# A change to a kernel

A Trainium2 kernel in raw Bass. Each change is traced through the code before it is run; then its result is given, and at the end why.

## The inputs

The reference program's inputs, by name, type and shape:

~~~text
x: float32 [64, 128, 256]
adj: int32 [64, 128, 128]
L0_gnn_ln1_g: float32 [256]
L0_gnn_ln1_b: float32 [256]
L0_gnn_ln2_g: float32 [256]
L0_gnn_ln2_b: float32 [256]
L0_gnn_wq: float32 [256, 256]
L0_gnn_bq: float32 [256]
L0_gnn_wk: float32 [256, 256]
L0_gnn_bk: float32 [256]
L0_gnn_wv: float32 [256, 256]
L0_gnn_bv: float32 [256]
L0_gnn_wo: float32 [256, 256]
L0_gnn_bo: float32 [256]
L0_gnn_w1: float32 [256, 1024]
L0_gnn_b1: float32 [1024]
L0_gnn_w2: float32 [1024, 256]
L0_gnn_b2: float32 [256]
L1_gnn_Wq: float32 [256, 256]
L1_gnn_Wk: float32 [256, 256]
L1_gnn_Wv: float32 [256, 256]
L1_gnn_Wo: float32 [256, 256]
L1_gnn_bo: float32 [256]
L1_gnn_gamma: float32 [256]
L1_gnn_beta: float32 [256]
~~~

## The kernel

This version passes the check below. Parts that the changes do not touch are left out, as marked.

~~~python
import concourse.bass as bass
from concourse import mybir
from contextlib import ExitStack
GRAPHS, NODES, D = 64, 128, 256
HEADS = 8
HD = D // HEADS
HIDDEN = 4 * D
PER = 4
GROUPS = GRAPHS // PER
TOK = PER * NODES
KT = D // 128
HT = HIDDEN // 128
HPT = 128 // HD
EPS = 1e-5
SCALE0 = 1.0 / float(HD) ** 0.5
SCALE1 = 1.0 / float(D) ** 0.5
MASKED = -1.0e30
CONSTS = 4
SPLIT = {n: i + 1 for i, n in enumerate(("wk", "wq", "wv", "wo", "w1", "w2", "qk1", "vo1"))}
ALL = slice(None)
LN_STEPS = 14
def build(nc, x, adj, ln1_g, ln1_b, ln2_g, ln2_b, wq, bq, wk, bk, wv, bv, wo, bo, w1, b1, w2, b2,
          wq1, wk1, wv1, wo1, bo1, gamma, beta, out):
    f32, f32r, i32 = mybir.dt.float32, mybir.dt.float32r, mybir.dt.int32
    ALU, ACT, AX = mybir.AluOpType, mybir.ActivationFunctionType, mybir.AxisListType
    x_v = x.rearrange("(g b) n d -> g n b d", b=PER)
    adj_v = adj.rearrange("(g b) q k -> g q b k", b=PER)
    out_v = out.rearrange("(g b) n d -> g n b d", b=PER)
    with ExitStack() as ctx:
        def sb(name, shape, dt=f32):
            return ctx.enter_context(nc.sbuf_tensor(name, shape, dt))
        def sem(name):
            return ctx.enter_context(nc.semaphore(name))
        def parts(name, shape):
            return sb(name + "_hi", shape, f32r), sb(name + "_lo", shape, f32r)
        wq_p, wk_p, wv_p, wo_p = (parts(n, [128, KT, D]) for n in ("wq", "wk", "wv", "wo"))
        w1_p = parts("w1", [128, KT, HIDDEN])
        w2_p = parts("w2", [128, HT, D])
        qk1_p = parts("qk1", [128, KT, D])
        vo1_p = parts("vo1", [128, KT, D])
        cols = {n: sb(n + "_c", [128, KT]) for n in ("ln1_g", "ln1_b", "ln2_g", "ln2_b", "bq", "bk", "bv")}
        b1_c = sb("b1_c", [128, HT])
        ln1_gs = sb("ln1_gs", [128, KT])
        bv_cols = sb("bv_cols", [128, KT, 128])
# ... lines 45 to 58 left out
        v_one = sb("v_one", [128, PER, HEADS, HD + 1])
        p_s = sb("p_s", [128, 2, HEADS, NODES])
        neg_max = sb("neg_max", [128, 2, HEADS])
        pT = sb("pT", [128, 2, HEADS, NODES])
        rsum = sb("rsum", [128, 2, HEADS])
        attn = sb("attn", [128, 2, D])
# ... lines 65 to 69 left out
        h_f = sb("h_f", [128, 2, TOK])
        hT = parts("hT", [128, HT, TOK])
        x2 = sb("x2", [128, PER, D])
        x2_bo = sb("x2_bo", [128, PER, D])
        p1 = sb("p1", [128, PER, NODES])
        neg_max1 = sb("neg_max1", [128, PER])
        sum1 = sb("sum1", [128, PER])
        rsum1 = sb("rsum1", [128, PER])
        y = sb("y", [128, PER, D])
        outs = sb("outs", [128, PER, D])
        x2T = [part[:, 0:KT, :] for part in hT]
        nxT = [part[:, KT:2 * KT, :] for part in hT]
        x2T_f = p_s[:, 0, :, :].rearrange("p h n -> p (h n)").rearrange("p (t n) -> p t n", t=KT)
        tT = p_s[:, 1, :, :].rearrange("p h n -> p (h n)").rearrange("p (t n) -> p t n", t=KT)
        vo = pT[:, 0, :, :].rearrange("p h n -> p (h n)").rearrange("p (b d) -> p b d", b=PER)
        p1T = pT[:, 1, 0:PER, :]
        raw = {"wk": x1[:, 0:KT, :], "wq": x1[:, KT:2 * KT, :]}
        raw["wv"], raw["wo"] = (h_f[:, i, :].rearrange("p (t n) -> p t n", t=KT) for i in range(2))
        raw["w1"] = p_s[:, :, :, :].rearrange("p a h n -> p (a h n)").rearrange("p (t n) -> p t n", t=KT)
        raw["w2"] = pT[:, :, :, :].rearrange("p a h n -> p (a h n)").rearrange("p (t n) -> p t n", t=HT)
        raw["wq1"], raw["wk1"] = x2[:, 0:KT, :], x2[:, KT:2 * KT, :]
        raw["wv1"], raw["wo1"] = y[:, 0:KT, :], y[:, KT:2 * KT, :]
        l1_T = {"wq1": outs[:, 0:KT, :], "wk1": outs[:, KT:2 * KT, :], "wv1": x2_bo[:, 0:KT, :]}
        lns = {n: dict(stats=sb(f"stats{n}", [128, PER, 6]), mv=sb(f"mv{n}", [128, PER, 2]),
                       ve=sb(f"ve{n}", [128, PER]), rstd=sb(f"rstd{n}", [128, PER]),
                       shift=sb(f"shift{n}", [128, PER])) for n in (1, 2, 3)}
        bank = [ctx.enter_context(nc.psum_tensor(f"bank{i}", [128, 512], f32)) for i in range(8)]
        w_load = {n: sem(f"{n}_load") for n in ("wk", "wq", "wv", "wo", "w1", "w2", "l1")}
        ln1_load, col_load, row_load = sem("ln1_load"), sem("col_load"), sem("row_load")
        x_load = sem("x_load")
        adj_load = sem("adj_load")
        out_store = sem("out_store")
        consts = sem("consts")
        k_zero = sem("k_zero")
        act_hi, dve_lo = sem("act_hi"), sem("dve_lo")
        pe_shift, dve_shift = sem("pe_shift"), sem("dve_shift")
        pe_l1, dve_l1 = sem("pe_l1"), sem("dve_l1")
        stand_dve, stand_pool = sem("stand_dve"), sem("stand_pool")
        pe_nxT = sem("pe_nxT")
        pe_k, pe_q, pe_v = sem("pe_k"), sem("pe_q"), sem("pe_v")
        pe_s, pe_pT, pe_av = sem("pe_s"), sem("pe_pT"), sem("pe_av")
        pe_attnT, pe_wo = sem("pe_attnT"), sem("pe_wo")
        pe_n2T = sem("pe_n2T")
        pe_up = sem("pe_up")
        pe_down = sem("pe_down")
        pe_x2T = sem("pe_x2T")
        pe_t, pe_vo = sem("pe_t"), sem("pe_vo")
        pe_s1, pe_p1T = sem("pe_s1"), sem("pe_p1T")
        pe_av1 = sem("pe_av1")
        act_nxT, act_k = sem("act_nxT"), sem("act_k")
        act_v = sem("act_v")
        act_q = sem("act_q")
        act_p = sem("act_p")
        act_pT, act_attnT = sem("act_pT"), sem("act_attnT")
# ... lines 124 to 133 left out
        dve_n2T = sem("dve_n2T")
        dve_h_hi, dve_h = sem("dve_h_hi"), sem("dve_h")
        dve_x2 = sem("dve_x2")
        dve_x2T_hi, dve_x2T = sem("dve_x2T_hi"), sem("dve_x2T")
        dve_t, dve_vo = sem("dve_t"), sem("dve_vo")
        dve_s1 = sem("dve_s1")
        dve_p1T, dve_r1 = sem("dve_p1T"), sem("dve_r1")
        dve_y = sem("dve_y")
        ln_pool = {n: sem(f"ln{n}_pool") for n in (1, 2, 3)}
        pool_adj = sem("pool_adj")
        pool_bias = sem("pool_bias")
        pool_pen1 = sem("pool_pen1")
        pool_xbo, pool_x1b, pool_x2b = sem("pool_xbo"), sem("pool_x1b"), sem("pool_x2b")
        pool_out = sem("pool_out")
        weight_loads = [("w1", raw["w1"], w1), ("wo", raw["wo"], wo), ("w2", raw["w2"], w2),
                        ("l1", raw["wq1"], wq1), ("l1", raw["wk1"], wk1), ("l1", raw["wv1"], wv1), ("l1", raw["wo1"], wo1)]
        ln1_loads = [(cols["ln1_g"], ln1_g), (cols["ln1_b"], ln1_b)]
        col_loads = [(cols["bk"], bk), (cols["bq"], bq), (cols["bv"], bv), (cols["ln2_g"], ln2_g),
                     (cols["ln2_b"], ln2_b), (b1_c, b1)]
        row_loads = [(rows["bo"], bo), (rows["b2"], b2), (rows["bo1"], bo1), (rows["gamma"], gamma),
                     (rows["beta"], beta)]
        LN1_ALL, COLS_ALL, ROWS_ALL = 16 * len(ln1_loads), 16 * len(col_loads), 16 * len(row_loads)
        L1_ALL = 16 * 4
        block = ctx.enter_context(nc.Block())
        @block.sync
        def _(sp):
            def load_x(g):
                sp.wait_ge(ln_dve[1], LN_STEPS * g)
                sp.wait_ge(pool_xbo, g)
                sp.dma_start(xs[:, :, :], x_v[g]).then_inc(x_load, 16)
            def load_adj(g):
                sp.wait_ge(pool_adj, g)
                sp.dma_start(adj_i[:, :, :], adj_v[g]).then_inc(adj_load, 16)
            def load_weight(n, dst, src):
                sp.dma_start(dst, src.rearrange("(t p) n -> p t n", p=128)).then_inc(w_load[n], 16)
            def store(g):
                sp.wait_ge(pool_out, 2 * g + 2)
                sp.dma_start(out_v[g], outs[:, :, :]).then_inc(out_store, 16)
            load_x(0)
            for n, src in (("wk", wk), ("wq", wq), ("wv", wv)):
                load_weight(n, raw[n], src)
            load_adj(0)
            for n, dst, src in weight_loads:
                load_weight(n, dst, src)
            for dst, src in row_loads:
# ... lines 179 to 191 left out
        def _(pe):
            mm, tr = nc.tensor.matmul, nc.tensor.transpose
            def mm3(out, a, b, first=True, last=True):
                (a_hi, a_lo), (b_hi, b_lo) = a, b
                mm(out, a_hi, b_hi, start=first, stop=False)
                mm(out, a_hi, b_lo, start=False, stop=False)
                return mm(out, a_lo, b_hi, start=False, stop=last)
            def both(p, *index):
                return [part[index] for part in p]
            def shift_columns(dst, w, b, cols_out):
                for m in range(cols_out):
                    for t in range(KT):
                        last = mm(dst[:, m:m + 1], w[:, t, 128 * m:128 * m + 128], b[:, t:t + 1],
                                  start=(t == 0), stop=(t == KT - 1))
                return last
            def shifts_kq():
                pe.wait_ge(ln1_load, LN1_ALL)
                for i, n in enumerate(("wk", "wq")):
                    pe.wait_ge(w_load[n], 16)
                    last = shift_columns(bank[6][:, KT * i:KT * i + KT], raw[n], cols["ln1_b"], KT)
                last.then_inc(pe_shift, 1)
            def shifts_v_up():
                pe.wait_ge(w_load["wv"], 16)
                shift_columns(bank[7][:, 0:KT], raw["wv"], cols["ln1_b"], KT).then_inc(pe_shift, 1)
                pe.wait_ge(dve_shift, 3)
                pe.wait_ge(w_load["w1"], 16)
                pe.wait_ge(col_load, COLS_ALL)
                shift_columns(bank[6], raw["w1"], cols["ln2_b"], HT).then_inc(pe_shift, 1)
                pe.wait_ge(dve_shift, 6)
                pe.wait_ge(w_load["wo"], 16)
                for t in range(KT):
                    last = mm(bank[7][:, 0:D], bv_cols[:, t, :], raw["wo"][:, t, :], start=(t == 0), stop=(t == KT - 1))
                last.then_inc(pe_shift, 1)
            def l1_transpose(i):
                pe.wait_ge(w_load["l1"], L1_ALL)
                if i < 2:
                    pe.wait_ge(dve_shift, 8)
                else:
                    pe.wait_ge(dve_l1, 1)
                for c in range(KT):
                    for r in range(KT):
                        last = tr(bank[7 - i % 2][:, D * c + 128 * r:D * c + 128 * r + 128],
                                  raw[("wq1", "wk1", "wv1")[i]][:, r, 128 * c:128 * c + 128], ident[:, :])
                last.then_inc(pe_l1, 1)
            def l1_product(k):
                pe.wait_ge(dve_l1, 2 + k)
                n, rhs = (("wq1", l1_T["wk1"]), ("wv1", raw["wo1"]))[k]
                for m in range(KT):
                    for c in range(KT):
                        last = mm(bank[6 + k][:, D * m:D * m + D], l1_T[n][:, c, 128 * m:128 * m + 128],
                                  rhs[:, c, :], start=(c == 0), stop=(c == KT - 1))
                last.then_inc(pe_l1, 1)
            def layer1_weights(step):
                if step == 0:
                    l1_transpose(0)
                    l1_transpose(1)
                if step == 1:
                    l1_transpose(2)
                if step == 2:
                    l1_product(0)
                    l1_product(1)
            def nodes(b):
                return slice(128 * b, 128 * b + 128)
            def norm_transpose(g):
                pe.wait_ge(ln_dve[1], LN_STEPS * g + LN_STEPS)
                pe.wait_ge(act_pT, 4 * g)
                pe.wait_ge(dve_pT, 4 * g)
                for t in range(KT):
                    for b in range(PER):
                        last = tr(bank[2 + t][:, nodes(b)], nx[:, b, 128 * t:128 * t + 128], ident[:, :])
                last.then_inc(pe_nxT, 1)
            def project_k(g, m):
                pe.wait_ge(dve_nxT, 2 * g + 2)
                for t in range(KT):
                    last = mm3(bank[2 + m][:, :], both(wk_p, ALL, t, nodes(m)), both(nxT, ALL, t),
                               t == 0, t == KT - 1)
                last.then_inc(pe_k, 1)
            def project_q(g):
                pe.wait_ge(dve_s, 4 * g)
                for m in range(KT):
                    for t in range(KT):
                        last = mm3(bank[m][:, :], both(wq_p, ALL, t, nodes(m)), both(nxT, ALL, t),
                                   t == 0, t == KT - 1)
                    last.then_inc(pe_q, 1)
            def project_v(g):
                pe.wait_ge(dve_attn, 4 * g)
                pe.wait_ge(dve_x1, 4 * g)
                for half in range(2):
                    for b in (2 * half, 2 * half + 1):
                        for t in range(KT):
                            last = mm3(bank[4 + half][:, D * (b % 2):D * (b % 2) + D],
                                       both(nxT, ALL, t, nodes(b)), both(wv_p, ALL, t), t == 0, t == KT - 1)
                    last.then_inc(pe_v, 1)
            def scores(g, b):
                if b == 0:
                    pe.wait_ge(act_q, 2 * g + 2)
                    pe.wait_ge(act_k, 4 * g + 4)
                    pe.wait_ge(dve_k, 4 * g + 4)
                else:
                    pe.wait_ge(dve_s, 4 * g + b)
                for t in range(KT):
                    last = mm(bank[t][:, :], qT[:, t, nodes(b)], k_diag[:, t, :, nodes(b)], start=True, stop=True)
                last.then_inc(pe_s, 1)
            def p_transpose(g, b):
                pe.wait_ge(act_p, 4 * g + b + 1)
                if b > 0:
                    pe.wait_ge(act_pT, 4 * g + b)
                    pe.wait_ge(dve_pT, 4 * g + b)
                for h in range(HEADS):
                    last = tr(bank[2 + h // HPT][:, nodes(h % HPT)], p_s[:, b % 2, h, :], ident[:, :])
                last.then_inc(pe_pT, 1)
            def attend(g, b):
                pe.wait_ge(act_pT, 4 * g + b + 1)
                pe.wait_ge(dve_pT, 4 * g + b + 1)
                pe.wait_ge(act_v, 2 * g + 2)
                pe.wait_ge(dve_attn, 4 * g + b)
                for h in range(HEADS):
                    last = mm(bank[4][:, (HD + 1) * h:(HD + 1) * (h + 1)], pT[:, b % 2, h, :],
                              v_one[:, b, h, :], start=True, stop=True)
                last.then_inc(pe_av, 1)
            def attn_transpose(g, b):
                pe.wait_ge(dve_attn, 4 * g + b + 1)
                pe.wait_ge(dve_x1, 4 * g + b)
                for t in range(KT):
                    last = tr(bank[5][:, nodes(t)], attn[:, b % 2, 128 * t:128 * t + 128], ident[:, :])
                last.then_inc(pe_attnT, 1)
            def out_project(g, b):
                pe.wait_ge(dve_attnT, 4 * g + b + 1)
                for t in range(KT):
                    last = mm3(bank[5][:, 0:D], both(attnT, ALL, b % 2, t), both(wo_p, ALL, t), t == 0, t == KT - 1)
                last.then_inc(pe_wo, 1)
            def n2_transpose(g):
                pe.wait_ge(ln_dve[2], LN_STEPS * g + LN_STEPS)
                pe.wait_ge(dve_y, 4 * g)
                for t in range(KT):
                    for b in range(PER):
                        last = tr(bank[6 + t][:, nodes(b)], n2[:, b, 128 * t:128 * t + 128], ident[:, :])
                last.then_inc(pe_n2T, 1)
            def mlp_up(g, j):
                if j == 0:
                    pe.wait_ge(dve_n2T, 2 * g + 2)
                elif j >= 2:
                    pe.wait_ge(act_h, HT * g + j - 1)
                for t in range(KT):
                    last = mm3(bank[6 + j % 2][:, :], both(w1_p, ALL, t, nodes(j)), both(n2T, ALL, t),
                               t == 0, t == KT - 1)
                last.then_inc(pe_up, 1)
            def mlp_down(g, b):
                pe.wait_ge(act_h, HT * g + HT)
                if b >= 2:
                    pe.wait_ge(dve_x2, 4 * g + b - 1)
                for j in range(HT):
                    if b == 0:
                        pe.wait_ge(dve_h, HT * g + j + 1)
                    last = mm3(bank[6 + b % 2][:, 0:D], both(hT, ALL, j, nodes(b)), both(w2_p, ALL, j),
                               j == 0, j == HT - 1)
                last.then_inc(pe_down, 1)
            def x2_transpose(g):
                pe.wait_ge(dve_x2, 4 * g + 4)
                for t in range(KT):
                    for b in range(PER):
                        last = tr(bank[6 + t][:, nodes(b)], x2[:, b, 128 * t:128 * t + 128], ident[:, :])
                last.then_inc(pe_x2T, 1)
            def t_project(g):
                pe.wait_ge(dve_x2T, 2 * g + 2)
                for m in range(KT):
                    for t in range(KT):
                        last = mm3(bank[6 + m][:, :], both(qk1_p, ALL, t, nodes(m)), both(x2T, ALL, t),
                                   t == 0, t == KT - 1)
                    last.then_inc(pe_t, 1)
            def scores1(g):
                pe.wait_ge(act_t, g + 1)
                pe.wait_ge(dve_t, g + 1)
                for b in range(PER):
                    for t in range(KT):
                        last = mm(bank[6][:, nodes(b)], tT[:, t, nodes(b)], x2T_f[:, t, nodes(b)],
                                  start=(t == 0), stop=(t == KT - 1))
                last.then_inc(pe_s1, 1)
            def vo_project(g, half):
                if half == 1:
                    pe.wait_ge(dve_s1, g + 1)
                for b in (2 * half, 2 * half + 1):
                    for t in range(KT):
                        last = mm3(bank[7 - half][:, D * (b % 2):D * (b % 2) + D], both(x2T, ALL, t, nodes(b)),
                                   both(vo1_p, ALL, t), t == 0, t == KT - 1)
                last.then_inc(pe_vo, 1)
            def p1_transpose(g):
                pe.wait_ge(act_p1, 4 * g + 4)
                pe.wait_ge(act_vo, g + 1)
                for b in range(PER):
                    last = tr(bank[7][:, nodes(b)], p1[:, b, :], ident[:, :])
                last.then_inc(pe_p1T, 1)
# ... lines 384 to 391 left out
            def turn(gp, ga, gb):
                P, A, B = gp is not None, ga is not None, gb is not None
                if B:
                    for j in range(HT):
                        mlp_up(gb, j)
                for k in range(PER + 1):
                    if A and k < PER:
                        scores(ga, k)
                    if A and k >= 1:
                        p_transpose(ga, k - 1)
                    if A and k >= 2:
                        attn_transpose(ga, k - 2)
                    if B and k < PER:
                        mlp_down(gb, k)
                    if B and k == PER:
                        x2_transpose(gb)
                    if A and not B:
                        layer1_weights(k)
                    if A and k >= 1:
                        attend(ga, k - 1)
                    if A and k >= 2:
                        out_project(ga, k - 2)
                if P:
                    norm_transpose(gp)
                if B:
                    t_project(gb)
                if A:
                    attn_transpose(ga, PER - 1)
                if P:
                    project_k(gp, 0)
                if B:
                    scores1(gb)
                if A:
                    out_project(ga, PER - 1)
                if B:
                    vo_project(gb, 0)
                    vo_project(gb, 1)
                    p1_transpose(gb)
                if P:
                    project_k(gp, 1)
                if B:
                    attend1(gb)
                if P:
                    project_q(gp)
                if A:
                    n2_transpose(ga)
                if P:
                    project_v(gp)
            shifts_kq()
            pe.wait_ge(consts, CONSTS)
            norm_transpose(0)
            for m in range(KT):
                pe.wait_ge(dve_lo, SPLIT["wk"])
                project_k(0, m)
            pe.wait_ge(dve_lo, SPLIT["wq"])
            project_q(0)
            pe.wait_ge(dve_lo, SPLIT["wv"])
            project_v(0)
            shifts_v_up()
            turn(1, 0, None)
            turn(2, 1, 0)
            with pe.Fori(2, GROUPS - 1) as g:
                turn(g + 1, g, g - 1)
            turn(None, GROUPS - 1, GROUPS - 2)
            turn(None, None, GROUPS - 1)
        @block.scalar
        def _(act):
            run = nc.scalar.activation
            for loads, loaded in ((ln1_loads, ln1_load), (col_loads, col_load)):
                for dst, src in loads:
                    with nc.allow_non_contiguous_dma(reason="a bias vector onto partitions"):
                        act.dma_start(dst[:, :], src.rearrange("(t p) -> p t", p=128)).then_inc(loaded, 16)
            def identity(dst, src, **kw):
                return run(dst, src, ACT.Identity, **kw)
            def high(n, w, gain=None):
                act.wait_ge(w_load[n], 16)
                if gain is None:
                    last = run(w[0][:, :, :], raw[n], ACT.Copy)
                else:
                    for t in range(KT):
                        last = run(w[0][:, t, :], raw[n][:, t, :], ACT.Copy, scale=gain[:, t:t + 1])
                last.then_inc(act_hi, 1)
            def layer1_weights(step):
                if step == 2:
                    for k, (w, scale) in enumerate(((qk1_p, SCALE1), (vo1_p, 1.0))):
                        act.wait_ge(pe_l1, 4 + k)
                        run(w[0][:, :, :], bank[6 + k][:, :].rearrange("p (m d) -> p m d", m=KT), ACT.Copy,
                            scale=scale).then_inc(act_hi, 1)
            def nxT_copy(g):
                act.wait_ge(pe_nxT, g + 1)
                for t in range(KT):
                    identity(nxT[0][:, t, :], bank[2 + t][:, :]).then_inc(act_nxT, 1)
            def k_copy(g):
                act.wait_ge(pe_k, 2 * g + 1)
                act.wait_ge(pe_s, 4 * g)
                for r in range(HPT):
                    s = slice(HD * r, HD * r + HD)
                    run(k_diag[s, 0, r, :], bank[2][s, :], ACT.Identity, bias=cols["bk"][s, 0:1]).then_inc(act_k, 1)
            def q_copy(g):
                for t in range(KT):
                    act.wait_ge(pe_q, 2 * g + t + 1)
                    run(qT[:, t, :], bank[t][:, :], ACT.Identity, bias=cols["bq"][:, t:t + 1]).then_inc(act_q, 1)
            def v_copy(g):
                act.wait_ge(pe_av, 4 * g)
                for half in range(2):
                    act.wait_ge(pe_v, 2 * g + half + 1)
                    identity(v_one[:, 2 * half:2 * half + 2, :, 0:HD],
                             bank[4 + half][:, :].rearrange("p (b h d) -> p b h d", b=2, h=HEADS)).then_inc(act_v, 1)
            def exps(g, b):
                act.wait_ge(dve_s, 4 * g + b + 1)
                for h in range(HEADS):
                    last = run(p_s[:, b % 2, h, :], p_s[:, b % 2, h, :], ACT.Exp, scale=-1.0,
                               bias=neg_max[:, b % 2, h:h + 1])
                last.then_inc(act_p, 1)
            def pT_copy(g, b):
                act.wait_ge(pe_pT, 4 * g + b + 1)
                act.wait_ge(pe_av, 4 * g + max(b - 1, 0))
                run(pT[:, b % 2, 0:HPT, :], bank[2][:, :].rearrange("p (h n) -> p h n", h=HPT),
                    ACT.Identity).then_inc(act_pT, 1)
            def attnT_copy(g, b):
                act.wait_ge(pe_attnT, 4 * g + b + 1)
                act.wait_ge(pe_wo, 4 * g + max(b - 1, 0))
                run(attnT[0][:, b % 2, :, :], bank[5][:, 0:D].rearrange("p (t n) -> p t n", t=KT),
                    ACT.Identity).then_inc(act_attnT, 1)
            def n2T_copy(g):
                act.wait_ge(pe_n2T, g + 1)
                for t in range(KT):
                    identity(n2T[0][:, t, :], bank[6 + t][:, :]).then_inc(act_n2T, 1)
            def gelu(g, j):
                act.wait_ge(pe_up, HT * g + j + 1)
                act.wait_ge(dve_h, HT * g + max(j - 1, 0))
                run(h_f[:, j % 2, :], bank[6 + j % 2][:, :], ACT.Gelu, bias=b1_c[:, j:j + 1]).then_inc(act_h, 1)
            def x2T_copy(g):
                act.wait_ge(pe_x2T, g + 1)
                for t in range(KT):
                    identity(x2T_f[:, t, :], bank[6 + t][:, :]).then_inc(act_x2T, 1)
            def t_copy(g):
                act.wait_ge(pe_t, 2 * g + 1)
                run(tT[:, 0, :], bank[6][:, :], ACT.Identity).then_inc(act_t, 1)
            def exps1(g):
                act.wait_ge(dve_s1, g + 1)
                act.wait_ge(dve_r1, g)
                for b in range(PER):
                    run(p1[:, b, :], p1[:, b, :], ACT.Exp, scale=-1.0, bias=neg_max1[:, b:b + 1],
                        accum_out=sum1[:, b:b + 1]).then_inc(act_p1, 1)
            def vo_copy(g):
                act.wait_ge(pe_vo, 2 * g + 1)
                run(vo[:, 0:2, :], bank[7][:, :].rearrange("p (b d) -> p b d", b=2), ACT.Identity).then_inc(act_vo, 1)
            def turn(gp, ga, gb):
                P, A, B = gp is not None, ga is not None, gb is not None
                if B:
                    for j in range(HT):
                        gelu(gb, j)
                for k in range(PER + 1):
                    if A and k >= 1:
                        pT_copy(ga, k - 1)
                    if A and k >= 2:
                        attnT_copy(ga, k - 2)
                    if A and k < PER:
                        exps(ga, k)
                    if A and not B:
                        layer1_weights(k)
                if B:
                    x2T_copy(gb)
                if P:
                    nxT_copy(gp)
                if B:
                    t_copy(gb)
                if A:
                    attnT_copy(ga, PER - 1)
                if B:
                    exps1(gb)
                    vo_copy(gb)
                if P:
                    k_copy(gp)
                    q_copy(gp)
                if A:
                    n2T_copy(ga)
                if P:
                    v_copy(gp)
                if A:
                    run(gelu_probe[:, :], minus_half[:, 0:1], ACT.Gelu)
            act.wait_ge(consts, 3)
            run(gelu_probe[:, :], minus_half[:, 0:1], ACT.Copy)
            act.wait_ge(ln1_load, LN1_ALL)
            high("wk", wk_p, cols["ln1_g"])
            act.wait_ge(dve_shift, 1)
            high("wq", wq_p, ln1_gs)
            nxT_copy(0)
            high("wv", wv_p, cols["ln1_g"])
            high("wo", wo_p)
            act.wait_ge(k_zero, 1)
            act.wait_ge(dve_shift, 4)
            k_copy(0)
            act.wait_ge(col_load, COLS_ALL)
            high("w1", w1_p, cols["ln2_g"])
            q_copy(0)
            high("w2", w2_p)
            v_copy(0)
            turn(1, 0, None)
            turn(2, 1, 0)
            with act.Fori(2, GROUPS - 1) as g:
                turn(g + 1, g, g - 1)
            turn(None, GROUPS - 1, GROUPS - 2)
            turn(None, None, GROUPS - 1)
        @block.vector
        def _(dve):
            V = nc.vector
            V.memset(v_one[:, :, :, :], 1.0).then_inc(consts, 1)
            V.memset(minus_half[:, :], -0.5).then_inc(consts, 1)
            def low(dst, src, hi, gain=None):
                if gain is None:
                    return V.tensor_tensor(dst, src, hi.bitcast(f32), ALU.subtract)
                return V.scalar_tensor_tensor(out=dst, in0=src, scalar=gain, in1=hi.bitcast(f32),
                                              op0=ALU.mult, op1=ALU.subtract)
            def shifts_kq():
                dve.wait_ge(col_load, COLS_ALL)
                dve.wait_ge(pe_shift, 1)
                V.tensor_tensor(cols["bk"][:, :], bank[6][:, 0:KT], cols["bk"][:, :], ALU.add).then_inc(dve_shift, 1)
                V.tensor_tensor(cols["bq"][:, :], bank[6][:, KT:2 * KT], cols["bq"][:, :], ALU.add).then_inc(dve_shift, 1)
                dve.wait_ge(dve_shift, 3)
                V.tensor_scalar(cols["bq"][:, :], cols["bq"][:, :], SCALE0, None, ALU.mult).then_inc(dve_shift, 1)
            def shifts_v_up():
                dve.wait_ge(pe_shift, 2)
                V.tensor_tensor(cols["bv"][:, :], bank[7][:, 0:KT], cols["bv"][:, :], ALU.add).then_inc(dve_shift, 1)
                dve.wait_ge(dve_shift, 5)
                V.tensor_copy(bv_cols[:, :, :], cols["bv"][:, :, None].to_broadcast([128, KT, 128])).then_inc(dve_shift, 1)
                dve.wait_ge(pe_shift, 3)
                V.tensor_tensor(b1_c[:, :], bank[6][:, 0:HT], b1_c[:, :], ALU.add).then_inc(dve_shift, 1)
                dve.wait_ge(pe_shift, 4)
                dve.wait_ge(row_load, ROWS_ALL)
                V.tensor_tensor(rows["bo"][:, :], bank[7][:, 0:D], rows["bo"][:, :], ALU.add).then_inc(dve_shift, 1)
            def low_weight(n, w, gain=None):
                dve.wait_ge(act_hi, SPLIT[n])
                if gain is None:
                    last = low(w[1][:, :, :], raw[n], w[0][:, :, :])
                else:
                    for t in range(KT):
                        last = low(w[1][:, t, :], raw[n][:, t, :], w[0][:, t, :], gain[:, t:t + 1])
                last.then_inc(dve_lo, 1)
            def layer1_weights(step):
                for i, n in (((0, "wq1"), (1, "wk1")), ((2, "wv1"),), (), (), ())[step]:
                    dve.wait_ge(pe_l1, 1 + i)
                    V.tensor_copy(l1_T[n], bank[7 - i % 2][:, :].rearrange("p (c d) -> p c d", c=KT)).then_inc(dve_l1, 1)
                if step == 3:
                    for k, (n, w, scale) in enumerate((("qk1", qk1_p, SCALE1), ("vo1", vo1_p, 1.0))):
                        dve.wait_ge(act_hi, SPLIT[n])
                        low(w[1][:, :, :], bank[6 + k][:, :].rearrange("p (m d) -> p m d", m=KT), w[0][:, :, :],
                            scale).then_inc(dve_lo, 1)
            def moments(n, g, src):
                t, s, base = lns[n], ln_dve[n], LN_STEPS * g
                for b in range(PER):
                    V.bn_stats(t["stats"][:, b, :], src[:, b, :]).then_inc(s, 1)
                dve.wait_ge(s, base + 4)
                dve.sem_inc(stand_dve, 1)
                for b in range(PER):
                    V.bn_aggr(t["mv"][:, b, :], t["stats"][:, b, :]).then_inc(s, 1)
                dve.wait_ge(s, base + 8)
                dve.wait_ge(ln_pool[n], g)
                V.tensor_scalar(t["ve"][:, :], t["mv"][:, :, 1], EPS, None, ALU.add).then_inc(s, 1)
            def normed(n, g, src, dst):
                t, s, base = lns[n], ln_dve[n], LN_STEPS * g
                dve.wait_ge(ln_pool[n], g + 1)
# ... lines 655 to 660 left out
            def moments1(g):
                dve.wait_ge(x_load, 16 * g + 16)
                moments(1, g, xs)
            def norm1(g):
                dve.wait_ge(pe_nxT, g)
                normed(1, g, xs, nx)
            def nxT_low(g):
                for t in range(KT):
                    dve.wait_ge(act_nxT, 2 * g + t + 1)
                    low(nxT[1][:, t, :], bank[2 + t][:, :], nxT[0][:, t, :]).then_inc(dve_nxT, 1)
            def k_copy(g):
                dve.wait_ge(pe_k, 2 * g + 2)
                dve.wait_ge(pe_s, 4 * g)
                for r in range(HPT):
                    s = slice(HD * r, HD * r + HD)
                    V.tensor_scalar(k_diag[s, 1, r, :], bank[3][s, :], cols["bk"][s, 1:2], None,
                                    ALU.add).then_inc(dve_k, 1)
            def biased(g, b):
# ... lines 679 to 683 left out
                for h in range(HEADS):
                    last = V.tensor_tensor_reduce(p_s[:, b % 2, h, :], bank[h // HPT][:, NODES * (h % HPT):NODES * (h % HPT) + NODES],
                                                  bias0[:, b, :], -1.0, -3.0 * MASKED, ALU.add, ALU.min,
                                                  neg_max[:, b % 2, h:h + 1])
                last.then_inc(dve_s, 1)
            def pT_copy(g, b):
                dve.wait_ge(pe_pT, 4 * g + b + 1)
                dve.wait_ge(pe_av, 4 * g + max(b - 1, 0))
                V.tensor_copy(pT[:, b % 2, HPT:HEADS, :],
                              bank[3][:, :].rearrange("p (h n) -> p h n", h=HPT)).then_inc(dve_pT, 1)
            def normalise(g, b):
# ... lines 695 to 701 left out
            def residual1(g, b):
                dve.wait_ge(pe_wo, 4 * g + b + 1)
                if b == 0:
                    dve.wait_ge(pool_xbo, g + 1)
                    dve.wait_ge(pool_x1b, g)
                V.tensor_tensor(x1[:, b, :], bank[5][:, 0:D], x_bo[:, b, :], ALU.add).then_inc(dve_x1, 1)
            def moments2(g):
                dve.wait_ge(dve_x1, 4 * g + 4)
                moments(2, g, x1)
            def norm2(g):
                dve.wait_ge(pe_n2T, g)
                normed(2, g, x1, n2)
            def attnT_low(g, b):
                dve.wait_ge(act_attnT, 4 * g + b + 1)
                dve.wait_ge(pe_wo, 4 * g + max(b - 1, 0))
                low(attnT[1][:, b % 2, :, :], bank[5][:, 0:D].rearrange("p (t n) -> p t n", t=KT),
                    attnT[0][:, b % 2, :, :]).then_inc(dve_attnT, 1)
            def n2T_low(g):
                for t in range(KT):
                    dve.wait_ge(act_n2T, 2 * g + t + 1)
                    low(n2T[1][:, t, :], bank[6 + t][:, :], n2T[0][:, t, :]).then_inc(dve_n2T, 1)
            def h_split(g, j):
                dve.wait_ge(act_h, HT * g + j + 1)
                V.tensor_copy(hT[0][:, j, :], h_f[:, j % 2, :]).then_inc(dve_h_hi, 1)
                dve.wait_ge(dve_h_hi, HT * g + j + 1)
                low(hT[1][:, j, :], h_f[:, j % 2, :], hT[0][:, j, :]).then_inc(dve_h, 1)
            def residual2(g, b):
                dve.wait_ge(pe_down, 4 * g + b + 1)
                if b == 0:
                    dve.wait_ge(pool_x1b, g + 1)
                    dve.wait_ge(pool_x2b, g)
                    dve.wait_ge(pe_x2T, g)
                V.tensor_tensor(x2[:, b, :], bank[6 + b % 2][:, 0:D], x1_b2[:, b, :], ALU.add).then_inc(dve_x2, 1)
            def x2T_split(g):
                for t in range(KT):
                    dve.wait_ge(act_x2T, 2 * g + t + 1)
                    V.tensor_copy(x2T[0][:, t, :], x2T_f[:, t, :]).then_inc(dve_x2T_hi, 1)
                    dve.wait_ge(dve_x2T_hi, 2 * g + t + 1)
                    low(x2T[1][:, t, :], x2T_f[:, t, :], x2T[0][:, t, :]).then_inc(dve_x2T, 1)
            def t_copy(g):
                dve.wait_ge(pe_t, 2 * g + 2)
                V.tensor_copy(tT[:, 1, :], bank[7][:, :]).then_inc(dve_t, 1)
# ... lines 744 to 752 left out
            def vo_copy(g):
                dve.wait_ge(pe_vo, 2 * g + 2)
                V.tensor_copy(vo[:, 2:4, :], bank[6][:, :].rearrange("p (b d) -> p b d", b=2)).then_inc(dve_vo, 1)
            def p1T_copy(g):
                dve.wait_ge(pe_p1T, g + 1)
                V.tensor_copy(p1T, bank[7][:, :].rearrange("p (b n) -> p b n", b=PER)).then_inc(dve_p1T, 1)
                dve.wait_ge(act_p1, 4 * g + 4)
                V.reciprocal(rsum1[:, :], sum1[:, :]).then_inc(dve_r1, 1)
# ... lines 761 to 770 left out
            def moments3(g):
                dve.wait_ge(dve_y, 4 * g + 4)
                moments(3, g, y)
            def norm3(g):
                normed(3, g, y, y)
            def turn(gp, ga, gb, gc):
                P, A, B, C = gp is not None, ga is not None, gb is not None, gc is not None
                if B:
                    for j in range(HT):
                        h_split(gb, j)
                for k in range(PER + 1):
                    if A and k < PER:
                        biased(ga, k)
                    if A and k >= 1:
                        pT_copy(ga, k - 1)
                    if A and k >= 2:
                        attnT_low(ga, k - 2)
                    if A and not B:
                        layer1_weights(k)
                    if P and k == 0:
                        moments1(gp)
                    if C and k == 1:
                        moments3(gc)
                    if B and k < PER:
                        residual2(gb, k)
                    if B and k == PER:
                        x2T_split(gb)
                    if A and k >= 1:
                        normalise(ga, k - 1)
                    if A and k >= 2:
                        residual1(ga, k - 2)
                    if P and k == 1:
                        norm1(gp)
                    if C and k == 2:
                        norm3(gc)
                if P:
                    nxT_low(gp)
                if B:
                    t_copy(gb)
                if A:
                    attnT_low(ga, PER - 1)
                if B:
                    biased1(gb)
                if A:
                    residual1(ga, PER - 1)
                    moments2(ga)
                if B:
                    vo_copy(gb)
                    p1T_copy(gb)
                if A:
                    norm2(ga)
                if P:
                    k_copy(gp)
                if B:
                    residual3(gb)
                if A:
                    n2T_low(ga)
            moments1(0)
            dve.wait_ge(ln1_load, LN1_ALL)
            V.tensor_scalar(ln1_gs[:, :], cols["ln1_g"][:, :], SCALE0, None, ALU.mult).then_inc(dve_shift, 1)
            norm1(0)
            low_weight("wk", wk_p, cols["ln1_g"])
            nxT_low(0)
            shifts_kq()
            low_weight("wq", wq_p, ln1_gs)
            low_weight("wv", wv_p, cols["ln1_g"])
            low_weight("wo", wo_p)
            dve.wait_ge(k_zero, 1)
            k_copy(0)
            low_weight("w1", w1_p, cols["ln2_g"])
            low_weight("w2", w2_p)
            shifts_v_up()
            turn(1, 0, None, None)
            turn(2, 1, 0, None)
            turn(3, 2, 1, 0)
            with dve.Fori(3, GROUPS - 1) as g:
                turn(g + 1, g, g - 1, g - 2)
            turn(None, GROUPS - 1, GROUPS - 2, GROUPS - 3)
            turn(None, None, GROUPS - 1, GROUPS - 2)
            turn(None, None, None, GROUPS - 1)
        @block.gpsimd
        def _(pool):
            P = nc.gpsimd
            P.memset(ident[:, :], 0.0).then_inc(consts, 1)
            pool.wait_ge(consts, 3)
            P.affine_select(out=ident[:, :], in_=ident[:, :], compare_op=ALU.not_equal, fill=1.0, base=0,
                            pattern=[[-1, 128]], channel_multiplier=1).then_inc(consts, 1)
            P.memset(k_diag[:, :, :, :], 0.0).then_inc(k_zero, 1)
            def rstd(n, g):
                pool.wait_ge(ln_dve[n], LN_STEPS * g + 9)
                P.tensor_tensor(lns[n]["rstd"][:, :], lns[n]["ve"][:, :], minus_half[:, :], ALU.pow).then_inc(ln_pool[n], 1)
# ... lines 862 to 876 left out
            def x_plus_bo(g):
                pool.wait_ge(x_load, 16 * g + 16)
                pool.wait_ge(dve_x1, 4 * g)
                P.tensor_tensor(x_bo[:, :, :], xs[:, :, :],
                                rows["bo"][:, None, :].to_broadcast([128, PER, D]), ALU.add).then_inc(pool_xbo, 1)
            def mask1(g):
                pool.wait_ge(dve_s1, g)
                pool.sem_inc(stand_pool, 1)
                P.tensor_scalar(pen1[:, :, :], adj_f[:, :, :], 0.0, MASKED, ALU.is_equal, ALU.mult).then_inc(pool_pen1, 1)
            def x1_plus_b2(g):
                pool.wait_ge(dve_x1, 4 * g + 4)
                pool.wait_ge(dve_x2, 4 * g)
                P.tensor_tensor(x1_b2[:, :, :], x1[:, :, :],
                                rows["b2"][:, None, :].to_broadcast([128, PER, D]), ALU.add).then_inc(pool_x1b, 1)
            def x2_plus_bo(g):
                pool.wait_ge(dve_x2, 4 * g + 4)
                pool.wait_ge(dve_y, 4 * g)
                P.tensor_tensor(x2_bo[:, :, :], x2[:, :, :],
                                rows["bo1"][:, None, :].to_broadcast([128, PER, D]), ALU.add).then_inc(pool_x2b, 1)
# ... lines 896 to 903 left out
            def turn(gp, ga, gb, gc):
                P, A, B, C = gp is not None, ga is not None, gb is not None, gc is not None
                if P:
                    rstd(1, gp)
                if C:
                    rstd(3, gc)
                    finish(gc)
                if B:
                    x2_plus_bo(gb)
                if A:
                    rstd(2, ga)
                    x1_plus_b2(ga)
                if P:
                    x_plus_bo(gp)
                if A:
                    mask1(ga)
                if P:
                    bias(gp)
            rstd(1, 0)
            bias(0)
            pool.wait_ge(dve_shift, 8)
            x_plus_bo(0)
            turn(1, 0, None, None)
# ... lines 927 to 933 left out
_INS = ['x', 'adj', 'L0_gnn_ln1_g', 'L0_gnn_ln1_b', 'L0_gnn_ln2_g', 'L0_gnn_ln2_b', 'L0_gnn_wq', 'L0_gnn_bq',
# ... lines 935 to 937 left out
def kernel(**inputs):
# ... lines 939 to 944 left out
    for name in _INS:
        a = _np.ascontiguousarray(inputs[name])
        arrays[f"in_{name}"] = a
        args.append(nc.dram_tensor(f"in_{name}", a.shape, _mybir.dt.from_np(a.dtype), kind="ExternalInput").ap())
    args.append(nc.dram_tensor("out_0", (GRAPHS, NODES, D), _mybir.dt.float32, kind="ExternalOutput").ap())
# ... lines 950 to 953 left out
~~~

## The check

Each version is built for the chip and then run in the instruction-level simulator with its race detector on. The run must end, and the outputs must be finite and agree with the reference within bounds. A version can fail by a data race, a semaphore race, a deadlock, NaN or inf, wrong values, a read of memory that it has not written, or a refusal by the build. The simulator fills memory that was never written with NaN and refuses most reads of bytes that still belong to an earlier tile.

## Change 1, to the kernel above

~~~diff
--- before.py
+++ after.py
@@ -16,7 +16,7 @@
 SCALE1 = 1.0 / float(D) ** 0.5
 MASKED = -1.0e30
 CONSTS = 4
-SPLIT = {n: i + 1 for i, n in enumerate(("wk", "wq", "wv", "wo", "w1", "w2", "qk1", "vo1"))}
+SPLIT = {n: i + 1 for i, n in enumerate(("wk", "wq", "wv", "wo", "w2", "w1", "qk1", "vo1"))}
 ALL = slice(None)
 LN_STEPS = 14
 def build(nc, x, adj, ln1_g, ln1_b, ln2_g, ln2_b, wq, bq, wk, bk, wv, bv, wo, bo, w1, b1, w2, b2,
@@ -85,8 +85,8 @@
         p1T = pT[:, 1, 0:PER, :]
         raw = {"wk": x1[:, 0:KT, :], "wq": x1[:, KT:2 * KT, :]}
         raw["wv"], raw["wo"] = (h_f[:, i, :].rearrange("p (t n) -> p t n", t=KT) for i in range(2))
-        raw["w1"] = p_s[:, :, :, :].rearrange("p a h n -> p (a h n)").rearrange("p (t n) -> p t n", t=KT)
-        raw["w2"] = pT[:, :, :, :].rearrange("p a h n -> p (a h n)").rearrange("p (t n) -> p t n", t=HT)
+        raw["w1"] = pT[:, :, :, :].rearrange("p a h n -> p (a h n)").rearrange("p (t n) -> p t n", t=KT)
+        raw["w2"] = p_s[:, :, :, :].rearrange("p a h n -> p (a h n)").rearrange("p (t n) -> p t n", t=HT)
         raw["wq1"], raw["wk1"] = x2[:, 0:KT, :], x2[:, KT:2 * KT, :]
         raw["wv1"], raw["wo1"] = y[:, 0:KT, :], y[:, KT:2 * KT, :]
         l1_T = {"wq1": outs[:, 0:KT, :], "wk1": outs[:, KT:2 * KT, :], "wv1": x2_bo[:, 0:KT, :]}
@@ -103,7 +103,7 @@
         k_zero = sem("k_zero")
         act_hi, dve_lo = sem("act_hi"), sem("dve_lo")
         pe_shift, dve_shift = sem("pe_shift"), sem("dve_shift")
-        pe_l1, dve_l1 = sem("pe_l1"), sem("dve_l1")
+        pe_l1, pe_l1_mm, dve_l1 = sem("pe_l1"), sem("pe_l1_mm"), sem("dve_l1")
         stand_dve, stand_pool = sem("stand_dve"), sem("stand_pool")
         pe_nxT = sem("pe_nxT")
         pe_k, pe_q, pe_v = sem("pe_k"), sem("pe_q"), sem("pe_v")
@@ -145,7 +145,7 @@
         pool_pen1 = sem("pool_pen1")
         pool_xbo, pool_x1b, pool_x2b = sem("pool_xbo"), sem("pool_x1b"), sem("pool_x2b")
         pool_out = sem("pool_out")
-        weight_loads = [("w1", raw["w1"], w1), ("wo", raw["wo"], wo), ("w2", raw["w2"], w2),
+        weight_loads = [("wo", raw["wo"], wo), ("w2", raw["w2"], w2), ("w1", raw["w1"], w1),
                         ("l1", raw["wq1"], wq1), ("l1", raw["wk1"], wk1), ("l1", raw["wv1"], wv1), ("l1", raw["wo1"], wo1)]
         ln1_loads = [(cols["ln1_g"], ln1_g), (cols["ln1_b"], ln1_b)]
         col_loads = [(cols["bk"], bk), (cols["bq"], bq), (cols["bv"], bv), (cols["ln2_g"], ln2_g),
@@ -210,9 +210,10 @@
                     pe.wait_ge(w_load[n], 16)
                     last = shift_columns(bank[6][:, KT * i:KT * i + KT], raw[n], cols["ln1_b"], KT)
                 last.then_inc(pe_shift, 1)
-            def shifts_v_up():
+            def shift_v():
                 pe.wait_ge(w_load["wv"], 16)
                 shift_columns(bank[7][:, 0:KT], raw["wv"], cols["ln1_b"], KT).then_inc(pe_shift, 1)
+            def shifts_up_bo():
                 pe.wait_ge(dve_shift, 3)
                 pe.wait_ge(w_load["w1"], 16)
                 pe.wait_ge(col_load, COLS_ALL)
@@ -224,9 +225,8 @@
                 last.then_inc(pe_shift, 1)
             def l1_transpose(i):
                 pe.wait_ge(w_load["l1"], L1_ALL)
-                if i < 2:
-                    pe.wait_ge(dve_shift, 8)
-                else:
+                pe.wait_ge(dve_shift, 8)
+                if i == 2:
                     pe.wait_ge(dve_l1, 1)
                 for c in range(KT):
                     for r in range(KT):
@@ -240,15 +240,17 @@
                     for c in range(KT):
                         last = mm(bank[6 + k][:, D * m:D * m + D], l1_T[n][:, c, 128 * m:128 * m + 128],
                                   rhs[:, c, :], start=(c == 0), stop=(c == KT - 1))
-                last.then_inc(pe_l1, 1)
-            def layer1_weights(step):
+                last.then_inc(pe_l1_mm, 1)
+            def weights(step):
                 if step == 0:
+                    shifts_up_bo()
+                if step == 1:
                     l1_transpose(0)
                     l1_transpose(1)
-                if step == 1:
-                    l1_transpose(2)
                 if step == 2:
                     l1_product(0)
+                    l1_transpose(2)
+                if step == 3:
                     l1_product(1)
             def nodes(b):
                 return slice(128 * b, 128 * b + 128)
@@ -406,7 +408,7 @@
                     if B and k == PER:
                         x2_transpose(gb)
                     if A and not B:
-                        layer1_weights(k)
+                        weights(k)
                     if A and k >= 1:
                         attend(ga, k - 1)
                     if A and k >= 2:
@@ -440,6 +442,7 @@
             shifts_kq()
             pe.wait_ge(consts, CONSTS)
             norm_transpose(0)
+            shift_v()
             for m in range(KT):
                 pe.wait_ge(dve_lo, SPLIT["wk"])
                 project_k(0, m)
@@ -447,7 +450,6 @@
             project_q(0)
             pe.wait_ge(dve_lo, SPLIT["wv"])
             project_v(0)
-            shifts_v_up()
             turn(1, 0, None)
             turn(2, 1, 0)
             with pe.Fori(2, GROUPS - 1) as g:
@@ -471,12 +473,15 @@
                     for t in range(KT):
                         last = run(w[0][:, t, :], raw[n][:, t, :], ACT.Copy, scale=gain[:, t:t + 1])
                 last.then_inc(act_hi, 1)
-            def layer1_weights(step):
-                if step == 2:
-                    for k, (w, scale) in enumerate(((qk1_p, SCALE1), (vo1_p, 1.0))):
-                        act.wait_ge(pe_l1, 4 + k)
-                        run(w[0][:, :, :], bank[6 + k][:, :].rearrange("p (m d) -> p m d", m=KT), ACT.Copy,
-                            scale=scale).then_inc(act_hi, 1)
+            def weights(step):
+                if step == 0:
+                    act.wait_ge(dve_lo, SPLIT["w1"])
+                if step in (2, 3):
+                    k = step - 2
+                    w, scale = ((qk1_p, SCALE1), (vo1_p, 1.0))[k]
+                    act.wait_ge(pe_l1_mm, 1 + k)
+                    run(w[0][:, :, :], bank[6 + k][:, :].rearrange("p (m d) -> p m d", m=KT), ACT.Copy,
+                        scale=scale).then_inc(act_hi, 1)
             def nxT_copy(g):
                 act.wait_ge(pe_nxT, g + 1)
                 for t in range(KT):
@@ -550,7 +555,7 @@
                     if A and k < PER:
                         exps(ga, k)
                     if A and not B:
-                        layer1_weights(k)
+                        weights(k)
                 if B:
                     x2T_copy(gb)
                 if P:
@@ -583,11 +588,11 @@
             act.wait_ge(k_zero, 1)
             act.wait_ge(dve_shift, 4)
             k_copy(0)
+            high("w2", w2_p)
+            q_copy(0)
+            v_copy(0)
             act.wait_ge(col_load, COLS_ALL)
             high("w1", w1_p, cols["ln2_g"])
-            q_copy(0)
-            high("w2", w2_p)
-            v_copy(0)
             turn(1, 0, None)
             turn(2, 1, 0)
             with act.Fori(2, GROUPS - 1) as g:
@@ -611,11 +616,12 @@
                 V.tensor_tensor(cols["bq"][:, :], bank[6][:, KT:2 * KT], cols["bq"][:, :], ALU.add).then_inc(dve_shift, 1)
                 dve.wait_ge(dve_shift, 3)
                 V.tensor_scalar(cols["bq"][:, :], cols["bq"][:, :], SCALE0, None, ALU.mult).then_inc(dve_shift, 1)
-            def shifts_v_up():
+            def shift_v():
                 dve.wait_ge(pe_shift, 2)
                 V.tensor_tensor(cols["bv"][:, :], bank[7][:, 0:KT], cols["bv"][:, :], ALU.add).then_inc(dve_shift, 1)
                 dve.wait_ge(dve_shift, 5)
                 V.tensor_copy(bv_cols[:, :, :], cols["bv"][:, :, None].to_broadcast([128, KT, 128])).then_inc(dve_shift, 1)
+            def shifts_up_bo():
                 dve.wait_ge(pe_shift, 3)
                 V.tensor_tensor(b1_c[:, :], bank[6][:, 0:HT], b1_c[:, :], ALU.add).then_inc(dve_shift, 1)
                 dve.wait_ge(pe_shift, 4)
@@ -629,15 +635,27 @@
                     for t in range(KT):
                         last = low(w[1][:, t, :], raw[n][:, t, :], w[0][:, t, :], gain[:, t:t + 1])
                 last.then_inc(dve_lo, 1)
-            def layer1_weights(step):
-                for i, n in (((0, "wq1"), (1, "wk1")), ((2, "wv1"),), (), (), ())[step]:
-                    dve.wait_ge(pe_l1, 1 + i)
-                    V.tensor_copy(l1_T[n], bank[7 - i % 2][:, :].rearrange("p (c d) -> p c d", c=KT)).then_inc(dve_l1, 1)
+            def l1_copy(i, n):
+                dve.wait_ge(pe_l1, 1 + i)
+                V.tensor_copy(l1_T[n], bank[7 - i % 2][:, :].rearrange("p (c d) -> p c d", c=KT)).then_inc(dve_l1, 1)
+            def l1_low(k, n, w, scale):
+                dve.wait_ge(act_hi, SPLIT[n])
+                low(w[1][:, :, :], bank[6 + k][:, :].rearrange("p (m d) -> p m d", m=KT), w[0][:, :, :],
+                    scale).then_inc(dve_lo, 1)
+            def weights(step):
+                if step == 0:
+                    low_weight("w1", w1_p, cols["ln2_g"])
+                    shifts_up_bo()
+                    dve.wait_ge(dve_lo, SPLIT["w1"])
+                if step == 1:
+                    l1_copy(0, "wq1")
+                    l1_copy(1, "wk1")
+                if step == 2:
+                    l1_copy(2, "wv1")
                 if step == 3:
-                    for k, (n, w, scale) in enumerate((("qk1", qk1_p, SCALE1), ("vo1", vo1_p, 1.0))):
-                        dve.wait_ge(act_hi, SPLIT[n])
-                        low(w[1][:, :, :], bank[6 + k][:, :].rearrange("p (m d) -> p m d", m=KT), w[0][:, :, :],
-                            scale).then_inc(dve_lo, 1)
+                    l1_low(0, "qk1", qk1_p, SCALE1)
+                if step == 4:
+                    l1_low(1, "vo1", vo1_p, 1.0)
             def moments(n, g, src):
                 t, s, base = lns[n], ln_dve[n], LN_STEPS * g
                 for b in range(PER):
@@ -786,7 +804,7 @@
                     if A and k >= 2:
                         attnT_low(ga, k - 2)
                     if A and not B:
-                        layer1_weights(k)
+                        weights(k)
                     if P and k == 0:
                         moments1(gp)
                     if C and k == 1:
@@ -835,11 +853,11 @@
             low_weight("wq", wq_p, ln1_gs)
             low_weight("wv", wv_p, cols["ln1_g"])
             low_weight("wo", wo_p)
+            shift_v()
             dve.wait_ge(k_zero, 1)
             k_copy(0)
-            low_weight("w1", w1_p, cols["ln2_g"])
             low_weight("w2", w2_p)
-            shifts_v_up()
+            dve.wait_ge(dve_lo, SPLIT["w2"])
             turn(1, 0, None, None)
             turn(2, 1, 0, None)
             turn(3, 2, 1, 0)
~~~

### Trace

1. The hunks in order.
- `SPLIT`: w2 becomes 5 and w1 becomes 6.
- `raw`: w1 moves to `pT`, w2 moves to `p_s`.
- New semaphore `pe_l1_mm`.
- `weight_loads`: order wo, w2, w1, then the four l1 loads.
- PE: `shifts_v_up` splits into `shift_v` (bank 7) and `shifts_up_bo` (banks 6, 7). `l1_transpose` always waits `dve_shift` 8. `l1_product` increments `pe_l1_mm`. `weights(step)` has a new schedule. `shift_v()` comes after `norm_transpose(0)`.
- ACT: `weights(0)` waits `dve_lo` 6; steps 2 and 3 produce qk1 and vo1 high parts. The preamble runs w2, q, v, w1.
- DVE: the same split, with `l1_copy`, `l1_low`, `weights` over steps 0 to 4. w1's low part moves into the turn, and a wait for `dve_lo` 5 stands before it.

2. Shapes. `pT` and `p_s` each hold 2·8·128 = 2048 floats per partition. KT·HIDDEN = 2·1024 and HT·D = 8·256 are both 2048, so both views fit. No SBUF growth. One semaphore is added.

3. Do the counts match `SPLIT`? ACT issues `high` for wk, wq, wv, wo, w2, w1: `act_hi` 1 to 6, then 7 (qk1) and 8 (vo1). DVE issues `low_weight` for wk, wq, wv, wo, w2, then w1 in `weights(0)`, then `l1_low` 7 and 8. Both match the new tuple.

4. Is raw w2 in `p_s` overwritten too soon? Its readers are ACT `high("w2")` and DVE `low_weight("w2")`; PE never reads it. The first printed write of `p_s` is the `tensor_tensor_reduce` in `biased(0, 0)`. Before it stands `dve.wait_ge(dve_lo, SPLIT["w2"])`, value 5, and that low part waited for `act_hi` 5. ACT's `exps(0, 0)` waits `dve_s` 1. The suspicion closes for both halves.

5. Is raw w1 in `pT` overwritten too soon? Readers: PE `shift_columns(bank[6], raw["w1"], ...)`, ACT `high("w1")`, DVE low part. First writers: both `pT_copy(0, 0)` at k = 1.
- DVE waits `dve_lo` 6 at the end of its `weights(0)`, and its low part waited for `act_hi` 6.
- ACT waits `dve_lo` 6 in its own `weights(0)`, ahead of k = 1.
- Both copies wait `pe_pT` 1, incremented by a transpose issued after the shift matmuls. The Trainium skill says matmuls complete in program order on TensorE. DVE has also waited `pe_shift` 3.
All three readers are covered.

6. `dve_shift` values: ln1_gs 1, bk 2, bq 3, bq scaled 4, bv 5, bv_cols 6, b1 7, bo 8. PE `shift_v` writes bank 7, which nothing used before. DVE reads it at `pe_shift` 2 and raises 5 and 6. PE `shifts_up_bo` waits 3 before bank 6, so the bk and bq reads are over, and 6 before bank 7, so the bv read is over and `bv_cols` is written. The same-engine read of bv stands behind `dve.wait_ge(dve_shift, 5)`. ACT `k_copy(0)` and `q_copy(0)` need bk and bq; the wait for 4 precedes both, and DVE had waited for `col_load`.

7. Preamble deadlock check. PE `shift_v` needs only the wv load. `project_k` needs `dve_lo` 1 and `dve_nxT` 2; `project_q` needs `dve_lo` 2; `project_v` needs `dve_lo` 3. ACT needs `dve_shift` 4 for `k_copy(0)`, which DVE reaches from `pe_shift` 1 before it needs `act_hi` 2. ACT then takes w2, `pe_q`, `pe_v` and w1; none depends on the DVE turn. DVE's `dve_lo` 5 depends on `act_hi` 5 and, by program order, on `pe_shift` 2, `k_zero` 1 and `pe_k` 2. No cycle.

8. Does moving `dve_shift` 8 into the turn close a cycle through Pool? Pool runs `rstd(1, 0)`, `bias(0)`, then `pool.wait_ge(dve_shift, 8)`. The body of `bias` is left out, and so are lines of `biased`; its call, however, stands before this wait, so `biased(0, 0)` can be served. DVE then runs low w1, `shifts_up_bo`, reaching 8. PE's part follows `scores(0, 0)`, which precedes any DVE turn work. `load_x(1)` waits `pool_xbo` 1, and `moments1(1)` comes after DVE's `weights(0)`. The row loads follow the weight loads on SP, ahead of later groups as far as the printed start shows. The chain runs forwards.

9. Layer 1, step 1. PE waits l1 = 64 and `dve_shift` 8, so banks 6 and 7 have been read. `l1_transpose(0)` writes bank 7 (`pe_l1` 1), `l1_transpose(1)` bank 6 (2). DVE copies them to the halves of `outs`, `dve_l1` 1 and 2.

10. Step 2. `l1_product(0)` waits `dve_l1` 2: both operands exist and bank 6 has been read. It writes bank 6, `pe_l1_mm` 1. `l1_transpose(2)` needs bank 7 read: `dve_l1` 1, met. It raises `pe_l1` 3; products no longer touch `pe_l1`, so `1 + i` = 3 means this transpose only. ACT waits `pe_l1_mm` 1 and reads bank 6 while PE writes bank 7: different banks.

11. Step 3. `l1_product(1)` waits `dve_l1` 3, so `l1_T["wv1"]` is written and bank 7 read; it raises `pe_l1_mm` 2. ACT reads bank 7 at 2 and raises `act_hi` 8. DVE `l1_low(0)` waits `act_hi` 7, after ACT's bank 6 read. DVE on bank 6 beside ACT on bank 7 is legal. At k = 4, `l1_low(1)` waits `act_hi` 8 and reads bank 7.

12. Cross-engine order in the turn. PE k = 1 needs `act_p` 1, from `exps(0, 0)` ahead of ACT's `weights(0)`. DVE k = 1 `pT_copy(0, 0)` needs `pe_pT` 1, before PE's `weights(1)`. PE k = 2 needs `act_p` 2 and `dve_attn` 1, both from k = 1. DVE `attnT_low(0, 0)` needs `act_attnT` 1, issued by ACT before its `weights(2)`. PE k = 3 needs `dve_l1` 3 from DVE k = 2; ACT's k = 3 wait follows its `exps(0, 3)`. Every wait points to an earlier program position.

13. Later reuse. `n2_transpose(0)` writes banks 6 and 7 after `ln_dve[2]` 14; those DVE instructions come after `l1_low(1)`, and VectorE is strict FIFO. Is that enough for a read then a write? `moments(2, ...)` depends on waits after it, and each DVE op drains before the next starts, so the read is finished. `h_f` (raw wv, wo) is first rewritten by `gelu(0, 0)` after `pe_up` 1 and after ACT saw `dve_lo` 6. `b1_c` is ordered: PE waited `dve_shift` 8 before `pe_up`. `w1_p` reaches `mlp_up` through `dve_n2T` 2. qk1 and vo1 reach PE through `dve_x2T` 2. `x2`, `y`, `outs` and `x2_bo` are rewritten only after PE has moved into the next turn.

14. Forecast: no fault was found. The riskiest new access is `pT_copy(0, 0)` writing `pT` over raw w1. It is closed by `act.wait_ge(dve_lo, SPLIT["w1"])`, the matching DVE wait and `pe_pT` 1. The remaining doubt is in the left-out SP lines and the body of `bias`, now that `dve_shift` 8 arrives later.

Verdict before the run: it passes the check (chance of passing: 89 in 100).

### Result

The version passed the check.

## Why change 1 passed

A near version failed with a data race:

~~~text
RaceCondition: Single-core race (core 0)
WRITE(pT) without proper synchronization with prior op READ(pT) which is DVE instruction #53, but this WRITE is only synchronized with DVE instructions through #52.
Prior Instruction I-2740 : DVE TensorScalarPtr wait:S[act_hi]>=6 out=[dt.float32r@w1_lo_set:[[2048, 128], [1, 1024]]] in=[dt.float32@pT_set:[[2048, 128], [1, 1024]], dt.float32@ln2_g_c_set:[[2, 128], [1, 1]], dt.float32@w1_hi_set:[[2048, 128], [1, 1024]]] op0=AluOpType.mult reverse0=False op1=AluOpType.subtract reverse1=False apply_transpose=False is_tensor_scalar_addr=False is_scalar_tensor_tensor=True is_tensor_tensor_scan=False negate_second_output=False 
[cut]
~~~

From that version to this one:

~~~diff
--- before.py
+++ after.py
@@ -475,4 +475,6 @@
                 last.then_inc(act_hi, 1)
             def weights(step):
+                if step == 0:
+                    act.wait_ge(dve_lo, SPLIT["w1"])
                 if step in (2, 3):
                     k = step - 2
@@ -645,4 +647,5 @@
                     low_weight("w1", w1_p, cols["ln2_g"])
                     shifts_up_bo()
+                    dve.wait_ge(dve_lo, SPLIT["w1"])
                 if step == 1:
                     l1_copy(0, "wq1")
~~~

The riskiest place is raw w1, which now lies in `pT`. DVE's `low_weight("w1", ...)` reads it inside turn step 0, after `biased(0, 0)`. At k = 1 both `pT_copy(0, 0)` functions overwrite it: ACT writes floats 0 to 511 per partition, DVE 512 to 1023.

Both copies wait for `pe_pT` 1. Behind that stand `act_p` 1 and then `dve_s` 1, an increment that DVE issues before the low part. That chain therefore says nothing about the low part's read.

The two added lines do. Each is a wait for `SPLIT["w1"]`, which is 6: `act.wait_ge(dve_lo, SPLIT["w1"])` on ACT and `dve.wait_ge(dve_lo, SPLIT["w1"])` on DVE.

The near version lacks both. Its message names the read: a DVE TensorScalarPtr, #53, waiting on `act_hi` 6, with `pT` elements 0 to 1023 in and `w1_lo` out. The write was synchronised only through #52, likely the last reduce of `biased(0, 0)`. The writer's line is cut; it is likely one of the two copies, and both overlap #53.

The deciding rule follows the message: on ACT or DVE, a write needs a wait or an explicit drain that covers the earlier read. In the old kernel `pT` held raw w2, whose low part preceded `biased(0, 0)`, so `dve_s` 1 covered that read.

The trace in hindsight. The forecast was right. Step 5 decided it: it names the three readers of raw w1 and both `dve_lo` 6 waits, the lines that the near version lacks.

Step 13 has one false reason: "each DVE op drains before the next starts". The Trainium skill's VectorE page says that a next op that is not held starts earlier, and that the DRAIN is no visibility fence. What supports the reuse of banks 6 and 7 is VectorE's strict FIFO and the later increments that PE waits for.

Step 8 rested partly on the left-out `bias` and SP lines, and step 12 on the left-out `normalise`. The pass settles both doubts for the simulator; a chip was not run.

To carry over. When a weight split that reads aliased scratch moves past the first instruction whose increment used to cover it, check that every engine that overwrites the scratch, the reading engine included, waits for the split's own increment or a later one that covers it (on the reading engine an explicit drain serves too).
